# A change to a kernel

A Trainium2 kernel in raw Bass. Each change is traced through the code before it is run; then its result is given, and at the end why.

## The kernel

This version passes the check below. Parts that the changes do not touch are left out, as marked.

~~~python
import numpy as np
import concourse.bass as bass
from concourse import mybir
from concourse.bass import ds
from contextlib import ExitStack
F32 = mybir.dt.float32
F16 = mybir.dt.float16
I32 = mybir.dt.int32
U32 = mybir.dt.uint32
ALU = mybir.AluOpType
ACT = mybir.ActivationFunctionType
AX = mybir.AxisListType
def early_fusion_layer(nc: bass.Bass, x, txt, w_emb, b_emb, pos, cls, w_qkv, b_qkv, gate_w, gate_bias,
                       w1, w2, w3, w1s, w2s, w3s, out):
    NS, CH, IMG, _ = x.shape
    NW, D = txt.shape[1], txt.shape[2]
    PATCH = 16
    SIDE = IMG // PATCH
    NP = SIDE * SIDE
    T = NP + 1 + NW
    NE, _, FI = w1.shape
    TOPK = 2
    DM, DT = 128, D - 128
    KC = CH * PATCH * PATCH // 128
    IC = FI // 128
    EPS = 1e-5
    SCALE = float(D) ** -0.5
    LIMIT = 10.0
    SILU_LIMIT = float(LIMIT / (1.0 + np.exp(-LIMIT)))
    G = 4
# ... lines 31 to 45 stand in the diff
            return ctx.enter_context(nc.sbuf_tensor(name, shape, dt))
        def sem(name):
            return ctx.enter_context(nc.semaphore(name))
# ... lines 49 to 53 left out
        ident16 = sb("ident16", [128, 128], F16)
        before = sb("before", [128, 128], F16)
# ... lines 56 to 58 left out
        logits = sb("logits", [128, NS * NE])
        mhalf = sb("mhalf", [128, G])
# ... lines 61 to 67 stand in the diff
            words = cols if dt != F16 else (cols + 1) // 2
            ap = arena[:, at:at + words]
            assert at + words <= ARENA, (at, words, ARENA)
            return (ap if dt == F32 else ap.bitcast(dt)), at + words
# ... lines 72 to 115 left out
        EQ = 8
# ... lines 117 to 122 left out
        zrow = emb[:, e0 + 5 * D:e0 + 6 * D].bitcast(F16)
        e0 += 6 * D
# ... lines 125 to 154 stand in the diff
            a, o = carve(o, NR)
            rt.append(a)
        best, o = carve(o, 8 * NS)
        best = best.rearrange("p (k t) -> p k t", k=8)
        mask16, o = carve(o, NR, F16)
        small, o = carve(o, 6 * NE)
# ... lines 161 to 175 stand in the diff
        const_ready = sem("const_ready")
        wemb_in, x_in0, x_in1, pos_in, txt_in, wq_in, gate_in = map(
            sem, ("wemb_in", "x_in0", "x_in1", "pos_in", "txt_in", "wq_in", "gate_in"))
        cls_sum, cls_row, pos_sum = sem("cls_sum"), sem("cls_row"), sem("pos_sum")
        x_patch = sem("x_patch")
        patch_t, patch_a, patch_v = sem("patch_t"), sem("patch_a"), sem("patch_v")
        emb_done, tok_a, tok_v = sem("emb_done"), sem("tok_a"), sem("tok_v")
        tok_t, tok_h = sem("tok_t"), sem("tok_h")
# ... lines 184 to 191 left out
        vc_full, vc_free = sem("vc_full"), sem("vc_free")
        s_full, max_ready, exp_done = sem("s_full"), sem("max_ready"), sem("exp_done")
        hi_ready, lo_ready, rows_out = sem("hi_ready"), sem("lo_ready"), [sem("rows_out0"), sem("rows_out1")]
        zero_out, idz_out = sem("zero_out"), sem("idz_out")
        e_abs, e_exp, mask_ready, rank_done, slots_ready, btab_ready = map(
            sem, ("e_abs", "e_exp", "mask_ready", "rank_done", "slots_ready", "btab_ready"))
        btab_shared = sem("btab_shared")
        ids_out, ids_in = sem("ids_out"), sem("ids_in")
# ... lines 200 to 214 stand in the diff
        UCOLS = [2 * FI, 2 * FI, IC * D]
        SHARED_W = [w1s, w3s, w2s]
        ROUTED_W = [w1, w3, w2]
# ... lines 218 to 226 left out
        for g in range(NG + 2):
            if g + 1 < NG:
                TR += [("xm", g + 1), ("xt", g + 1)]
            if 0 <= g - 1 < NG:
                TR += [("p", g - 1)]
# ... lines 232 to 237 stand in the diff
                VC += [("v", g, 0), ("v", g, 1)]
# ... lines 239 to 244 stand in the diff
        def _(sp):
            def load_unit(u):
# ... lines 247 to 249 left out
                src = SHARED_W[m] if e == NE else ROUTED_W[m][e]
                done = stage_in[u % 2]
# ... lines 252 to 276 left out
            for k in range(2):
                b1 = b_qkv[k * D:(k + 1) * D].rearrange("(p a) -> p a", a=1)
                sp.dma_start(bq[:, 2 * k:2 * k + 1], b1[0:DM, :]).then_inc(wq_in, 16)
                sp.dma_start(bq[0:DT, 2 * k + 1:2 * k + 2], b1[DM:D, :]).then_inc(wq_in, 16)
            sp.dma_start(gw_m, gate_w[0:DM, :]).then_inc(gate_in, 16)
            sp.dma_start(gw_t[0:DT, :], gate_w[DM:D, :]).then_inc(gate_in, 16)
            sp.dma_start(gbias[0:T, :], gate_bias.partition_broadcast(T)).then_inc(gate_in, 16)
            sp.wait_ge(cls_sum, 1)
# ... lines 285 to 300 stand in the diff
                if g < NG:
# ... lines 302 to 304 left out
                if g >= 2:
# ... lines 306 to 372 stand in the diff
                eng.wait_ge(patch_t, NPT // 2)
            P = SIDE * HALF
# ... lines 375 to 377 left out
        def _(pool):
            IO = bass.IndirectOffsetOnAxis
            links = [0]
            def link(ins):
                links[0] += 1
                ins.then_inc(pool_link, 1)
                pool.wait_ge(pool_link, links[0])
# ... lines 385 to 388 left out
            for m in (identf, ident16):
                pool.affine_select(out=m[:, :], in_=m[:, :], compare_op=ALU.not_equal, fill=1.0, base=0,
                                   pattern=[[-1, 128]], channel_multiplier=1).then_inc(const_ready, 1)
            pool.memset(zrow[:, :], 0.0).then_inc(const_ready, 1)
            pool.affine_select(out=before[:, :], in_=ones16[:, :], compare_op=ALU.is_gt, fill=0.0, base=0,
                               pattern=[[1, 128]], channel_multiplier=-1).then_inc(const_ready, 1)
            pool.memset(mhalf[:, :], -0.5).then_inc(const_ready, 1)
            pool.iota(rankof[:, :], pattern=[[-1, NE]], base=NE, channel_multiplier=0,
# ... lines 397 to 403 stand in the diff
            def unit_max(u):
# ... lines 405 to 421 left out
            for g in range(NG + 2):
# ... lines 423 to 433 left out
                if g >= 2:
                    pool.wait_ge(hi_ready, g - 1)
                    pool.tensor_tensor(rows[0:T, :, D:2 * D], xs[0:T, g % 2, :, :], rows[0:T, :, 0:D],
                                       ALU.subtract).then_inc(lo_ready, 1)
            pool.wait_ge(slots_ready, 1)
# ... lines 439 to 494 stand in the diff
        @block.scalar
        def _(act):
            def unit_hi(u):
# ... lines 498 to 500 left out
                at = w_at(e, m)
                act.activation(W16[:, at:at + n], stage[:, u % 2, 0:n], ACT.Copy,
                               scale=wscale[:, 3 * e + m:3 * e + m + 1]).then_inc(w_hi, 1)
# ... lines 504 to 544 left out
            for g in range(NG + 2):
# ... lines 546 to 582 left out
                if g >= 2:
                    bank = use_ready(act, "sm", g - 2)
                    act.activation(xsT[:, 0, :], banks[:, bank, 0:G * T], ACT.Copy).then_inc(tr_free, 1)
                    bank = use_ready(act, "st", g - 2)
                    act.activation(xsT[0:DT, 1, :], banks[0:DT, bank, 0:G * T], ACT.Copy).then_inc(tr_free, 1)
                    bank = use_ready(act, "gate", g - 2)
                    act.activation(logits[0:T, (g - 2) * G * NE:(g - 1) * G * NE], banks[0:T, bank, 0:G * NE],
                                   ACT.Copy, scale=1.0 / XSC).then_inc(tr_free, 1)
            act.wait_ge(e_abs, 1)
            act.activation(rt[1][0:T, :], rt[0][0:T, :], ACT.Exp).then_inc(e_exp, 1)
# ... lines 593 to 642 stand in the diff
            pe.wait_ge(const_ready, 1)
            def patch_transposes(f):
                pe.wait_ge(x_patch, CH * (f + 1))
                for n in range(f * 2 * KC, (f + 1) * 2 * KC):
# ... lines 647 to 649 left out
                    for w in range(3):
                        mm = pe.transpose(banks[:, n % 2, w * SIDE * HALF:(w + 1) * SIDE * HALF],
# ... lines 652 to 714 left out
            for g in range(NG + 2):
# ... lines 716 to 756 left out
                if g >= 2:
# ... lines 758 to 762 left out
                    for s in range(G):
                        cols = slice(s * T, (s + 1) * T)
                        dst = banks[0:T, bank, s * NE:(s + 1) * NE]
                        pe.matmul(dst, xsT[:, 0, cols], gw_m, start=True, stop=False)
                        mm = pe.matmul(dst, xsT[0:DT, 1, cols], gw_t[0:DT, :], start=False, stop=True)
                    mm.then_inc(tr_full, 1)
            pe.wait_ge(mask_ready, 1)
            pe.matmul(banks[0:T, 4, 0:NR], before[0:T, 0:T], mask16[0:T, :], start=True, stop=True)
# ... lines 771 to 799 stand in the diff
                        lo = W16[:, ds(at + 2 * FI, 128)]
                        pe.matmul(dst, hi, xT[:, q, 0, :], start=True, stop=False)
                        pe.matmul(dst, hi, xT[:, q, 1, :], start=False, stop=False)
                        pe.matmul(dst, lo, xT[:, q, 0, :], start=False, stop=False)
# ... lines 804 to 836 stand in the diff
            pe.wait_ge(w_lo, NU)
# ... lines 838 to 859 stand in the diff
            def link(ins):
                links[0] += 1
                ins.then_inc(dve_link, 1)
                dve.wait_ge(dve_link, links[0])
# ... lines 864 to 1054 left out
            def over_t(a, n=T):
                return a[0:n, :].unsqueeze(1).to_broadcast([n, NS, NE])
# ... lines 1057 to 1062 stand in the diff
                link(dve.tensor_tensor(tmp, biased, over_e(best[:, 0, :]), ALU.is_equal))
                link(dve.tensor_tensor(tmp, tmp, over_t(rankof), ALU.mult))
# ... lines 1065 to 1068 left out
                if k == 0:
                    link(dve.scalar_tensor_tensor(biased, pick, -3e38, biased, ALU.mult, ALU.add))
            link(dve.tensor_tensor(best[R, 4, :], best[R, 2, :], best[R, 3, :], ALU.add))
# ... lines 1072 to 1078 stand in the diff
            link(dve.tensor_copy(a, banks[:, 5, 0:NR]))
            n = 1
            while n < NS:
                dve.tensor_copy(b[:, 0:n * NE], a[:, 0:n * NE])
                link(dve.tensor_tensor(b[:, n * NE:], a[:, n * NE:], a[:, 0:(NS - n) * NE], ALU.add))
                a, b = b, a
# ... lines 1085 to 1092 stand in the diff
            while n < NE:
                dve.tensor_copy(c1[:, 0:n], c0[:, 0:n])
                link(dve.tensor_tensor(c1[:, n:], c0[:, n:], c0[:, 0:NE - n], ALU.add))
# ... lines 1096 to 1113 stand in the diff
                                              ALU.is_ge, ALU.add))
            dve.tensor_copy(btab[:, PA:PA + PR], blk[:, 0, :])
            link(dve.memset(bscale[:, :, PA:PA + PR], 0.0))
            for e in range(NE):
                link(dve.tensor_scalar(blk[:, 1, :], blk[:, 0, :], float(e), None, ALU.is_equal))
                for k in range(5):
                    row = bscale[:, k, PA:PA + PR]
# ... lines 1121 to 1178 stand in the diff
        'L0_ffn_w1s', 'L0_ffn_w2s', 'L0_ffn_w3s']
def kernel(**inputs):
# ... lines 1181 to 1186 left out
    for name in _INS:
        a = _np.ascontiguousarray(inputs[name])
        arrays[f"in_{name}"] = a
        args.append(nc.dram_tensor(f"in_{name}", a.shape, _mybir.dt.from_np(a.dtype), kind="ExternalInput").ap())
# ... lines 1191 to 1193 left out
    args.append(nc.dram_tensor("out", (b, tokens, d), _mybir.dt.float32, kind="ExternalOutput").ap())
# ... lines 1195 to 1197 left out
~~~

## The check

Each version is built for the chip and then run in the instruction-level simulator with its race detector on. The run must end, and the outputs must be finite and agree with the reference within bounds. A version can fail by a data race, a semaphore race, a deadlock, NaN or inf, wrong values, a read of memory that it has not written, or a refusal by the build. The simulator fills memory that was never written with NaN and refuses most reads of bytes that still belong to an earlier tile. The race detector takes semaphore waits and drains, with what follows from them, as order. Queue order serves between TensorE's matmuls and transposes, except in the row-tile case below; on another engine it does not order a compute instruction's write after an earlier compute instruction's read, whatever the distance. It also counts as data races, when nothing orders them, two engines on one PSUM bank and 32-partition quadrant, reads included; two matmuls from different row tiles of one tiling mode into one bank and quadrant; and two Pool instructions in which different Q7 cores both read or both write the same 16 partitions, the cores being counted from each operand's start partition. A wait on an engine's compute instruction covers its earlier compute instructions. Most reads of SBUF or PSUM bytes last written under another tensor's name are refused, padding included.

## Change 1, to the kernel above

~~~diff
--- before.py
+++ after.py
@@ -31,15 +31,19 @@
     NG = NS // G
     XSC = 2.0 ** 11
     HSC = 2.0 ** 9
+    BW, SUB = 256, 2
     HALF = NS // 2
-    PA = -(-HALF * T // 128)
-    PR = (NS * T * TOPK + NE * 127) // 128
-    NPOS = PA + PR + PA
-    GAP = PA * 128 - HALF * T
-    xrows = nc.dram_tensor("xrows", [2 * PA * 128, 2 * D], F16).ap()
-    yshared = nc.dram_tensor("yshared", [2 * PA * 128, D], F32).ap()
-    yrouted = nc.dram_tensor("yrouted", [PR * 128, D], F32).ap()
-    slot_token = nc.dram_tensor("slot_token", [128 * PR, 1], I32).ap()
+    NTOK = NS * T
+    PS = -(-NTOK // BW)
+    PA = 8
+    PB = PS - PA
+    PR = (NTOK * TOPK + NE * (BW - 1)) // BW
+    NPOS = PS + PR
+    NSUB = PR * SUB
+    xrows = nc.dram_tensor("xrows", [PS * BW, 2 * D], F16).ap()
+    yshared = nc.dram_tensor("yshared", [PS * BW, D], F32).ap()
+    yrouted = nc.dram_tensor("yrouted", [PR * BW, D], F32).ap()
+    slot_table = nc.dram_tensor("slot_table", [128 * NSUB, 2], I32).ap()
     ctx = ExitStack()
     with ctx:
         def sb(name, shape, dt=F32):
@@ -61,7 +65,8 @@
         gbias = sb("gbias", [128, NE])
         btab = sb("btab", [128, NPOS + 2], I32)
         bscale = sb("bscale", [128, 5, NPOS + 2])
-        token_slot = sb("token_slot", [128, NS], I32)
+        yscale = sb("yscale", [128, NPOS, SUB])
+        pairs = sb("pairs", [128, NS, TOPK, 2])
         ARENA = 13200
         arena = sb("arena", [128, ARENA])
         def carve(at, cols, dt=F32):
@@ -125,30 +130,27 @@
         xpatch = emb[:, e0:e0 + CH * PATCH * IMG].rearrange("p (c w v) -> p c w v", c=CH, w=SIDE)
         assert e0 + CH * PATCH * IMG <= (NE * WE - EMB) // 2
         o = 0
-        xrow, o = carve(o, 2 * 2 * D, F16)
-        xT, o = carve(o, 2 * 4 * 128, F16)
-        HC = IC // 2
-        HW_ = HC * 128
+        xrow, o = carve(o, 2 * SUB * 2 * D, F16)
+        xT, o = carve(o, 2 * 4 * BW, F16)
+        ND = 3
+        HC = IC // ND
+        HW_ = HC * BW
         act_s, o = carve(o, 2 * HW_)
-        act_t, o = carve(o, 2 * HW_)
         act_h, o = carve(o, 2 * HW_)
-        hhi, o = carve(o, 4 * HW_, F16)
-        hlo, o = carve(o, 4 * HW_, F16)
-        ysb, o = carve(o, 2 * D)
-        yin, o = carve(o, 4 * 3 * D)
-        gidx, o = carve(o, 2)
-        tidx, o = carve(o, 8)
-        xrow = xrow.rearrange("p (r c) -> p r c", r=2)
+        hhi, o = carve(o, ND * HW_, F16)
+        hlo, o = carve(o, ND * HW_, F16)
+        ysb, o = carve(o, 2 * SUB * D)
+        yin, o = carve(o, 2 * G * D)
+        gidx, o = carve(o, 2 * SUB)
+        xrow = xrow.rearrange("p (r s c) -> p r s c", r=2, s=SUB)
         xT = xT.rearrange("p (r k c) -> p r k c", r=2, k=4)
         act_s = act_s.rearrange("p (r c) -> p r c", r=2)
-        act_t = act_t.rearrange("p (r c) -> p r c", r=2)
         act_h = act_h.rearrange("p (r c) -> p r c", r=2)
-        hhi = hhi.rearrange("p (q r c) -> p q r c", q=2, r=2)
-        hlo = hlo.rearrange("p (q r c) -> p q r c", q=2, r=2)
-        ysb = ysb.rearrange("p (r c) -> p r c", r=2)
-        yin = yin.rearrange("p (t k d) -> p t k d", t=4, k=3)
+        hhi = hhi.rearrange("p (r c) -> p r c", r=ND)
+        hlo = hlo.rearrange("p (r c) -> p r c", r=ND)
+        ysb = ysb.rearrange("p (r s d) -> p r s d", r=2, s=SUB)
+        yin = yin.rearrange("p (r g d) -> p r g d", r=2, g=G)
         gidx = gidx.bitcast(U32)
-        tidx = tidx.bitcast(U32)
         NR = NS * NE
         rt = []
         for _ in range(7):
@@ -161,15 +163,14 @@
         small = small.rearrange("p (k e) -> p k e", k=6)
         blk, o = carve(o, 2 * PR)
         blk = blk.rearrange("p (k b) -> p k b", k=2)
-        ids, o = carve(o, PR)
-        ids = ids.bitcast(I32)
+        ids, o = carve(o, 2 * NSUB)
+        ids = ids.rearrange("p (b k) -> p b k", k=2)
         slots, o = carve(o, 2 * NS)
         slots = slots.bitcast(I32).rearrange("p (k t) -> p k t", k=2)
         pidx, o = carve(o, 2 * NS)
         pidx = pidx.bitcast(I32).rearrange("p (k t) -> p k t", k=2)
         tmpi, o = carve(o, 2 * NS)
         tmpi = tmpi.bitcast(I32).rearrange("p (k t) -> p k t", k=2)
-        wts = sb("wts", [128, 2, NS])
         rankof = sb("rankof", [128, NE])
         iotab = sb("iotab", [128, PR])
         banks = ctx.enter_context(nc.psum_tensor("banks", [128, 8, 512], F32))
@@ -200,15 +201,15 @@
         xrow_in = [sem("xrow_in0"), sem("xrow_in1")]
         xrow_got = [sem("xrow_got0"), sem("xrow_got1")]
         xt_full, xt_ready = sem("xt_full"), sem("xt_ready")
-        gu_full, g_used, u_used = sem("gu_full"), sem("g_used"), sem("u_used")
+        gu_full = sem("gu_full")
         silu_ready, clamp_ready, hid_ready = sem("silu_ready"), sem("clamp_ready"), sem("hid_ready")
         hhi_ready, hlo_ready = sem("hhi_ready"), sem("hlo_ready")
         y_full, y_ready = sem("y_full"), sem("y_ready")
         y_out = [sem("y_out0"), sem("y_out1")]
-        gidx_ready, tidx_ready = sem("gidx_ready"), sem("tidx_ready")
-        yin_in = [sem(f"yin_in{k}") for k in range(4)]
-        yin_got = [sem(f"yin_got{k}") for k in range(4)]
-        ysum1, ysum2, tile_done = sem("ysum1"), sem("ysum2"), sem("tile_done")
+        gidx_ready, yscale_ready = sem("gidx_ready"), sem("yscale_ready")
+        yin_in = [sem("yin_in0"), sem("yin_in1")]
+        shared_added, first_added = sem("shared_added"), sem("first_added")
+        second_added = [sem(f"second_added{j}") for j in range(NS // G)]
         out_done = sem("out_done")
         UNITS = [(e, m) for e in [NE] + list(range(NE)) for m in range(3)]
         NU = len(UNITS)
@@ -232,6 +233,8 @@
             if 0 <= g - 2 < NG:
                 TR += [("sm", g - 2), ("st", g - 2), ("gate", g - 2)]
         TRNO = {u: n for n, u in enumerate(TR)}
+        def n_of(c, r):
+            return ND * c + r
         VC = []
         for g in range(NG + 1):
             if g < NG:
@@ -239,6 +242,12 @@
             if g >= 1:
                 VC += [("c", g - 1, 0), ("c", g - 1, 1)]
         VCNO = {u: n for n, u in enumerate(VC)}
+        LOADS_AT = {}
+        for j in range(2, NG):
+            last = -(-(j + 1) * G * T // BW) - 1
+            LOADS_AT.setdefault(max(last, PA - 1) + PR if last >= PA else PA + PR - 2, []).append(j)
+        ADD_AT = {j: c + 2 for c, js in LOADS_AT.items() for j in js}
+        ZERO_DMAS = -(-(PS * BW - NTOK) // 128)
         NPT = 2 * KC * 2
         block = ctx.enter_context(nc.Block())
         @block.sync
@@ -285,16 +294,17 @@
             sp.dma_start(h[NP:NP + 1, :, :], row0[0:1, 2 * D:3 * D].unsqueeze(1).to_broadcast([1, NS, D])
                          ).then_inc(cls_row, 16)
             sp.wait_ge(const_ready, 3)
-            sp.dma_start(xrows[HALF * T:PA * 128, :], zrow[0:GAP, :]).then_inc(zero_out, 16)
-            sp.dma_start(xrows[PA * 128 + HALF * T:2 * PA * 128, :], zrow[0:GAP, :]).then_inc(zero_out, 16)
-            sp.dma_start(slot_token.rearrange("(p b) a -> p (b a)", p=128), zrow[:, 0:2 * PR].bitcast(I32)
+            for at in range(NTOK, PS * BW, 128):
+                n = min(128, PS * BW - at)
+                sp.dma_start(xrows[at:at + n, :], zrow[0:n, :]).then_inc(zero_out, 16)
+            sp.dma_start(slot_table.rearrange("(p b) a -> p (b a)", p=128), zrow[:, 0:4 * NSUB].bitcast(I32)
                          ).then_inc(idz_out, 16)
             for u in range(2, UNITS_EMB + 1):
                 load_unit(u)
             def store_rows(g):
                 sp.wait_ge(hi_ready, g + 1)
                 sp.wait_ge(lo_ready, g + 1)
-                at = g * G * T + (GAP if g >= NG // 2 else 0)
+                at = g * G * T
                 sp.dma_start(xrows[at:at + G * T, :].rearrange("(g t) d -> t g d", g=G), rows[0:T, :, :]
                              ).then_inc(rows_out[g % 2], 16)
             for g in range(NG + 2):
@@ -306,67 +316,62 @@
                     store_rows(g - 2)
             for k in range(2):
                 sp.wait_ge(rows_out[k], 16 * (NG // 2))
-            sp.wait_ge(zero_out, 32)
+            sp.wait_ge(zero_out, 16 * ZERO_DMAS)
             def load_rows(c, i=0):
                 if c >= 2:
                     sp.wait_ge(xt_full, c - 1 + 2 * i)
-                sp.dma_start(xrow[:, c % 2, :], xrows[ds((c + 2 * i) * 128, 128), :]).then_inc(xrow_in[c % 2], 16)
+                at = (c - (PR if c >= PA else 0) + 2 * i) * BW
+                sp.dma_start(xrow[:, c % 2, :, :], xrows[ds(at, BW), :].rearrange("(s p) d -> p s d", s=SUB)
+                             ).then_inc(xrow_in[c % 2], 16)
             def store_y(c, i=0):
-                sp.wait_ge(y_ready, c + 1 + 2 * i)
+                sp.wait_ge(y_ready, SUB * (c + 1 + 2 * i))
                 if PA <= c < PA + PR:
-                    rows_of_y = yrouted[ds((c - PA + 2 * i) * 128, 128), :]
+                    rows_of_y = yrouted[ds((c - PA + 2 * i) * BW, BW), :]
                 else:
-                    rows_of_y = yshared[ds((c - (PR if c >= PA else 0) + 2 * i) * 128, 128), :]
-                sp.dma_start(rows_of_y, ysb[:, c % 2, :]).then_inc(y_out[c % 2], 16)
+                    rows_of_y = yshared[ds((c - (PR if c >= PA else 0) + 2 * i) * BW, BW), :]
+                sp.dma_start(rows_of_y.rearrange("(s p) d -> p s d", s=SUB), ysb[:, c % 2, :, :]
+                             ).then_inc(y_out[c % 2], 16)
+            def load_y(j):
+                last = -(-(j + 1) * G * T // BW) - 1
+                last += PR if last >= PA else 0
+                sp.wait_ge(y_out[0], 16 * (last // 2 + 1))
+                sp.wait_ge(y_out[1], 16 * ((last + 1) // 2))
+                if j >= 2:
+                    sp.wait_ge(shared_added, j - 1)
+                sp.dma_start(yin[0:T, j % 2, :, :], yshared[j * G * T:(j + 1) * G * T, :]
+                             .rearrange("(g t) d -> t g d", g=G)).then_inc(yin_in[j % 2], 16)
+            def store_out(j):
+                sp.wait_ge(second_added[j], 16 * G)
+                src = h[:, G * j:G * j + G, :]
+                dst = out[G * j:G * j + G, :, :]
+                sp.dma_start(dst[:, 1:NP + 1, :].rearrange("b t d -> t b d"), src[0:NP, :, :]).then_inc(out_done, 16)
+                sp.dma_start(dst[:, 0:1, :].rearrange("b t d -> t b d"), src[NP:NP + 1, :, :]).then_inc(out_done, 16)
+                sp.dma_start(dst[:, NP + 1:T, :].rearrange("b t d -> t b d"), src[NP + 1:T, :, :]).then_inc(out_done, 16)
             for c in range(4):
                 load_rows(c)
-            with sp.Fori(0, (PA - 5) // 2) as i:
+            with sp.Fori(0, (PA - 4) // 2) as i:
                 for s in range(2):
                     load_rows(4 + s, i)
                     store_y(s, i)
-            load_rows(PA - 1)
-            store_y(PA - 5)
             for c in range(PA - 4, PA):
                 store_y(c)
-            with sp.Fori(0, (PR - 2) // 2) as i:
+            load_y(0)
+            load_y(1)
+            with sp.Fori(0, (PR - 4) // 2) as i:
                 for s in range(2):
                     store_y(PA + s, i)
-            def load_y(t, k, gap):
-                sp.wait_ge(tile_done, t - 3)
-                sp.dma_start(yin[0:T, k, 0, :], yshared[ds(t * T + gap, T), :]).then_inc(yin_in[k], 16)
-            def store_out(t):
-                sp.wait_ge(tile_done, t + 4)
-                src = h[:, ds(t, 4), :]
-                dst = out[ds(t, 4), :, :]
-                sp.dma_start(dst[:, 1:NP + 1, :].rearrange("b t d -> t b d"), src[0:NP, :, :]).then_inc(out_done, 16)
-                sp.dma_start(dst[:, 0:1, :].rearrange("b t d -> t b d"), src[NP:NP + 1, :, :]).then_inc(out_done, 16)
-                sp.dma_start(dst[:, NP + 1:T, :].rearrange("b t d -> t b d"), src[NP + 1:T, :, :]).then_inc(out_done, 16)
-            def y_stored(c, i=0):
-                sp.wait_ge(y_out[0], 16 * (c // 2 + 1 + i))
-                sp.wait_ge(y_out[1], 16 * ((c - 1) // 2 + 1 + i))
-            L0 = PA + PR - 2
-            store_y(L0)
-            store_y(L0 + 1)
-            y_stored(L0 + 1)
-            for k in range(4):
-                sp.dma_start(yin[0:T, k, 0, :], yshared[k * T:(k + 1) * T, :]).then_inc(yin_in[k], 16)
-            NJ = (PA - 1) // 2
-            with sp.Fori(1, NJ) as j:
-                for s in range(2):
-                    store_y(L0 + 2 + s, j - 1)
-                y_stored(L0 + 1, j)
-                for k in range(4):
-                    load_y(4 * j + k, k, (j // 4) * GAP)
-                store_out(4 * (j - 1))
-            for c in range(L0 + 2 * NJ, NPOS):
-                store_y(c)
-            sp.wait_ge(y_out[0], 16 * ((NPOS + 1) // 2))
-            sp.wait_ge(y_out[1], 16 * (NPOS // 2))
-            for t in range(4 * NJ, NS):
-                load_y(t, t % 4, GAP)
-            for t in range(4 * (NJ - 1), NS, 4):
-                store_out(t)
-            sp.wait_ge(out_done, 48 * NS // 4)
+            store_y(PA + PR - 4)
+            load_rows(PA + PR + 1)
+            store_y(PA + PR - 3)
+            for c in range(PA + PR + 2, NPOS + 4):
+                if c < NPOS:
+                    load_rows(c)
+                store_y(c - 4)
+                for j in LOADS_AT.get(c - 4, []):
+                    load_y(j)
+            for j in range(NG):
+                store_out(j)
+            sp.wait_ge(out_done, 48 * NG)
         def patches_apart(eng, copy, f, c):
             eng.wait_ge(x_in0 if f == 0 else x_in1, 16 * HALF)
             if f == 1:
@@ -397,7 +402,7 @@
                       allow_small_or_imprecise_dtypes=True).then_inc(const_ready, 1)
             pool.iota(iotab[:, :], pattern=[[1, PR]], base=0, channel_multiplier=0,
                       allow_small_or_imprecise_dtypes=True).then_inc(const_ready, 1)
-            pool.iota(token_slot[:, :], pattern=[[HALF * T + GAP, 2], [T, HALF]], base=0,
+            pool.iota(pairs.bitcast(I32)[:, :, :, 0], pattern=[[T, NS], [0, TOPK]], base=0,
                       channel_multiplier=1).then_inc(const_ready, 1)
             pool.iota(btab[:, :], pattern=[[0, NPOS + 2]], base=NE, channel_multiplier=0).then_inc(const_ready, 1)
             pool.wait_ge(const_ready, 9)
@@ -439,56 +444,44 @@
             pool.wait_ge(idz_out, 16)
             for t in range(NS):
                 for k in range(TOPK):
-                    pool.indirect_dma_start(out=slot_token, out_offset=IO(pidx.bitcast(U32)[0:T, k, t:t + 1], 0),
-                                            in_=token_slot[0:T, t:t + 1], in_offset=None).then_inc(ids_out, 16)
+                    pool.indirect_dma_start(out=slot_table, out_offset=IO(pidx.bitcast(U32)[0:T, k, t:t + 1], 0),
+                                            in_=pairs.bitcast(I32)[0:T, t, k, :], in_offset=None).then_inc(ids_out, 16)
             pool.wait_ge(ids_out, 16 * NS * TOPK)
-            pool.dma_start(ids, slot_token.rearrange("(p b) a -> p (b a)", p=128)).then_inc(ids_in, 16)
+            pool.dma_start(ids.bitcast(I32), slot_table.rearrange("(p b) a -> p b a", p=128)).then_inc(ids_in, 16)
             pool.wait_ge(ids_in, 16)
             for k in range(2):
                 pool.wait_ge(rows_out[k], 16 * (NG // 2))
-            pool.wait_ge(zero_out, 32)
+            pool.wait_ge(zero_out, 16 * ZERO_DMAS)
             def gather_rows(c, i=0):
                 q = c % 2
                 pool.wait_ge(xt_full, c - 1 + 2 * i)
-                pool.tensor_copy(gidx[:, q:q + 1], ids.bitcast(U32)[:, ds(c - PA + 2 * i, 1)]).then_inc(gidx_ready, 1)
+                pool.tensor_copy(gidx[:, SUB * q:SUB * (q + 1)],
+                                 ids.bitcast(U32)[:, ds(SUB * (c - PA) + 2 * SUB * i, SUB), 0]).then_inc(gidx_ready, 1)
                 pool.compute_val(c - PA + 1 + 2 * i)
                 pool.wait_ge(ids_in, 16)
                 pool.wait_ge(gidx_ready, c - PA + 1 + 2 * i)
-                pool.indirect_dma_start(out=xrow[:, q, :], out_offset=None, in_=xrows,
-                                        in_offset=IO(gidx[:, q:q + 1], 0)).then_inc(xrow_got[q], 16)
-            def load_rows(c, i=0):
-                pool.wait_ge(xt_full, c - 1 + 2 * i)
-                pool.dma_start(xrow[:, c % 2, :], xrows[ds((c - PR + 2 * i) * 128, 128), :]
-                               ).then_inc(xrow_got[c % 2], 16)
-            def gather_y(t, k):
-                pool.tensor_copy(tidx[0:T, 2 * k:2 * k + 2], slots.bitcast(U32)[0:T, :, ds(t, 1)]
-                                 .rearrange("p k a -> p (k a)")).then_inc(tidx_ready, 1)
-                pool.compute_val(t + 1)
-                pool.wait_ge(slots_ready, 1)
-                pool.wait_ge(tidx_ready, t + 1)
-                for n in range(TOPK):
-                    pool.indirect_dma_start(out=yin[0:T, k, 1 + n, :], out_offset=None, in_=yrouted,
-                                            in_offset=IO(tidx[0:T, 2 * k + n:2 * k + n + 1], 0)).then_inc(yin_got[k], 16)
+                for u in range(SUB):
+                    pool.indirect_dma_start(out=xrow[:, q, u, :], out_offset=None, in_=xrows,
+                                            in_offset=IO(gidx[:, SUB * q + u:SUB * q + u + 1], 0)
+                                            ).then_inc(xrow_got[q], 16)
             with pool.Fori(0, PR // 2) as i:
                 for s in range(2):
                     gather_rows(PA + s, i)
-            load_rows(PA + PR)
-            for s in range(2):
-                load_rows(PA + PR + 1 + s)
+            for u in range(SUB):
+                pool.wait_ge(xt_full, PA + PR - 1)
+                pool.dma_start(xrow[:, (PA + PR) % 2, u, :], xrows[(PA * SUB + u) * 128:(PA * SUB + u + 1) * 128, :]
+                               ).then_inc(xrow_got[(PA + PR) % 2], 16)
             pool.wait_ge(y_out[0], 16 * ((PA + PR + 1) // 2))
             pool.wait_ge(y_out[1], 16 * ((PA + PR) // 2))
-            for k in range(4):
-                gather_y(k, k)
-            NJ = (PA - 1) // 2
-            with pool.Fori(1, NJ) as j:
-                for s in range(2):
-                    load_rows(PA + PR + 1 + s, j)
-                for k in range(4):
-                    pool.wait_ge(tile_done, 4 * j + k - 3)
-                    gather_y(4 * j + k, k)
-            for t in range(4 * NJ, NS):
-                pool.wait_ge(tile_done, t - 3)
-                gather_y(t, t % 4)
+            for first, last in ((0, 2), (2, 4), (4, 5), (5, 6), (6, 7), (7, 8)):
+                pool.wait_ge(shared_added, last)
+                for n in range(TOPK):
+                    if n == 1:
+                        pool.wait_ge(first_added, 16 * G * last)
+                    for t in range(G * first, G * last):
+                        pool.indirect_dma_start(out=h[0:T, t, :], out_offset=None, in_=yrouted,
+                                                in_offset=IO(slots.bitcast(U32)[0:T, n, t:t + 1], 0),
+                                                compute_op=ALU.add).then_inc(second_added[t // G] if n else first_added, 16)
         def use_ready(eng, kind, g):
             eng.wait_ge(tr_full, TRNO[kind, g] + 1)
             return 5 + TRNO[kind, g] % 3
@@ -593,50 +586,50 @@
             act.preload_act_table(ACT.Silu)
             def xt_evac(c, i=0):
                 act.wait_ge(xt_full, c + 1 + 2 * i)
-                act.activation(xT[:, c % 2, :, :], banks[:, 6 + c % 2, 0:256].bitcast(F16)
+                act.activation(xT[:, c % 2, :, :], banks[:, 6 + c % 2, :].bitcast(F16)
                                .rearrange("p (k c) -> p k c", k=4), ACT.Copy).then_inc(xt_ready, 1)
             def y_evac(c, i=0):
                 act.wait_ge(y_full, c + 1 + 2 * i)
                 if c >= 2:
                     act.wait_ge(y_out[c % 2], 16 * (c // 2 + i))
-                act.activation(ysb[:, c % 2, :], banks[:, 4 + c % 2, 0:D], ACT.Copy,
-                               scale=bscale[:, 4, ds(c + 2 * i, 1)]).then_inc(y_ready, 1)
+                for u in range(SUB):
+                    act.activation(ysb[:, c % 2, u, :], banks[:, 4 + u, 0:D], ACT.Copy,
+                                   scale=yscale[:, ds(c + 2 * i, 1), u]).then_inc(y_ready, 1)
             def step(c, i=0):
-                for r in range(2):
-                    n = 2 * c + r + 4 * i if type(i) is not int else 2 * c + r
-                    if r and type(i) is not int:
+                loop = type(i) is not int
+                for r in range(ND):
+                    n = ND * c + r + 2 * ND * i
+                    if r and loop:
                         act.compute_val(n + 1)
                         act.wait_ge(e_exp, 1)
                     act.wait_ge(gu_full, n + 1)
-                    act.activation(act_s[:, r, :], banks[:, r, 0:HW_], ACT.Silu,
+                    act.activation(act_s[:, n_of(c, r) % 2, :], banks[:, n_of(c, r) % 2, 0:HW_], ACT.Silu,
                                    scale=bscale[:, 0, ds(c + 2 * i, 1)]).then_inc(silu_ready, 1)
-                    if r == 0:
-                        if c + 1 < NPOS:
-                            xt_evac(c + 1, i)
-                        if c >= 2:
-                            y_evac(c - 2, i)
+                    if r == 1 and c + 1 < NPOS:
+                        xt_evac(c + 1, i)
                     if r:
                         act.wait_ge(e_exp, 1)
                     act.wait_ge(hid_ready, n + 1)
-                    act.activation(hhi[:, c % 2, r, :], act_h[:, r, :], ACT.Copy,
+                    act.activation(hhi[:, r, :], act_h[:, n_of(c, r) % 2, :], ACT.Copy,
                                    scale=bscale[:, 3, ds(c + 2 * i, 1)]).then_inc(hhi_ready, 1)
+                    if r == 1 and c >= 1:
+                        y_evac(c - 1, i)
             act.wait_ge(btab_shared, 1)
             xt_evac(0)
-            step(0)
-            step(1)
-            with act.Fori(0, (PA - 3) // 2) as i:
+            for c in range(4):
+                step(c)
+            with act.Fori(0, (PA - 4) // 2) as i:
                 for s in range(2):
-                    step(2 + s, i)
-            step(PA - 1)
+                    step(4 + s, i)
             act.wait_ge(btab_ready, 1)
+            act.wait_ge(yscale_ready, 1)
             with act.Fori(0, PR // 2) as i:
                 for s in range(2):
                     step(PA + s, i)
-            with act.Fori(0, (PA - 1) // 2) as i:
+            with act.Fori(0, (PB - 1) // 2) as i:
                 for s in range(2):
                     step(PA + PR + s, i)
             step(NPOS - 1)
-            y_evac(NPOS - 2)
             y_evac(NPOS - 1)
         @block.tensor
         def _(pe):
@@ -771,29 +764,32 @@
             pe.matmul(banks[:, 5, 0:NR], ones16[0:T, :], mask16[0:T, :], start=True, stop=True).then_inc(rank_done, 1)
             def row_transposes(c, i=0):
                 q = c % 2
-                if c < PA:
-                    pe.wait_ge(xrow_in[q], 16 * (c // 2 + 1 + i))
+                if PA <= c <= PA + PR:
+                    pe.wait_ge(xrow_got[q], 16 * SUB * ((c - PA) // 2 + 1 + i))
                 else:
-                    pe.wait_ge(xrow_got[q], 16 * (c // 2 - (PA + 1 - q) // 2 + 1 + i))
+                    pe.wait_ge(xrow_in[q], 16 * (len([p for p in range(q, c + 1, 2) if not PA <= p <= PA + PR]) + i))
                 if c >= 2:
                     pe.wait_ge(xt_ready, c - 1 + 2 * i)
-                dst = banks[:, 6 + q, 0:256].bitcast(F16)
-                for k in range(2):
-                    pe.transpose(dst[:, k * 128:(k + 1) * 128], xrow[:, q, k * D:k * D + DM], ident16[:, :])
-                    for part in range(2):
-                        mm = pe.transpose(dst[64 * part:64 * part + 64, (2 + k) * 128:(3 + k) * 128],
-                                          xrow[:, q, k * D + DM:(k + 1) * D], ident16[:, :])
+                dst = banks[:, 6 + q, :].bitcast(F16)
+                for u in range(SUB):
+                    for k in range(2):
+                        pe.transpose(dst[:, k * BW + u * 128:k * BW + (u + 1) * 128],
+                                     xrow[:, q, u, k * D:k * D + DM], ident16[:, :])
+                        for part in range(2):
+                            at = (2 + k) * BW + u * 128
+                            mm = pe.transpose(dst[64 * part:64 * part + 64, at:at + 128],
+                                              xrow[:, q, u, k * D + DM:(k + 1) * D], ident16[:, :])
                 mm.then_inc(xt_full, 1)
-            def up_half(c, i, r, base):
+            def up_third(c, i, r, base):
                 q = c % 2
-                n = 2 * c + r + 4 * i
-                pe.wait_ge(xt_ready, c + 1 + 2 * i)
-                if c >= 1:
-                    pe.wait_ge(silu_ready, n - 1)
-                    pe.wait_ge(clamp_ready, n - 1)
+                n = ND * c + r + 2 * ND * i
+                if r == 0:
+                    pe.wait_ge(xt_ready, c + 1 + 2 * i)
+                if n_of(c, r) >= 2:
+                    pe.wait_ge(hid_ready, n - 1)
                 for k in range(HC):
                     for m in range(2):
-                        dst = banks[:, 2 * m + r, k * 128:(k + 1) * 128]
+                        dst = banks[:, 2 * m + n_of(c, r) % 2, k * BW:(k + 1) * BW]
                         at = base + m * WU + (HC * r + k) * 128
                         hi = W16[:, ds(at, 128)]
                         tails = W16[:, ds(at + FI, 128)]
@@ -804,33 +800,34 @@
                         pe.matmul(dst, tails, xT[:, q, 2, :], start=False, stop=False)
                         mm = pe.matmul(dst, tails, xT[:, q, 3, :], start=False, stop=True)
                 mm.then_inc(gu_full, 1)
-            def down_half(c, i, r, base):
-                q = c % 2
-                n = 2 * c + r + 4 * i
-                pe.wait_ge(hlo_ready, n + 1)
-                if r == 0 and c >= 2:
-                    pe.wait_ge(y_ready, c - 1 + 2 * i)
+            def down_third(c, i, r, base):
+                pe.wait_ge(hlo_ready, ND * c + r + 1 + 2 * ND * i)
+                if r == 0 and c >= 1:
+                    pe.wait_ge(y_ready, SUB * (c + 2 * i))
                 for k in range(HC):
                     at = base + 2 * WU + (HC * r + k) * D
                     hi = W16[:, ds(at, D)]
                     lo = W16[:, ds(at + IC * D, D)]
-                    dst = banks[:, 4 + q, 0:D]
-                    cols = slice(k * 128, (k + 1) * 128)
-                    first, last = r == 0 and k == 0, r == 1 and k == HC - 1
-                    pe.matmul(dst, hhi[:, q, r, cols], hi, start=first, stop=False)
-                    pe.matmul(dst, hhi[:, q, r, cols], lo, start=False, stop=False)
-                    mm = pe.matmul(dst, hlo[:, q, r, cols], hi, start=False, stop=last)
-                if r == 1:
+                    first, last = r == 0 and k == 0, r == ND - 1 and k == HC - 1
+                    for u in range(SUB):
+                        dst = banks[:, 4 + u, 0:D]
+                        cols = slice(k * BW + u * 128, k * BW + (u + 1) * 128)
+                        pe.matmul(dst, hhi[:, r, cols], hi, start=first, stop=False)
+                        pe.matmul(dst, hlo[:, r, cols], hi, start=False, stop=False)
+                        mm = pe.matmul(dst, hhi[:, r, cols], lo, start=False, stop=last)
+                if r == ND - 1:
                     mm.then_inc(y_full, 1)
             def step(c, i, up, down):
-                up_half(c, i, 0, up)
+                up_third(c, i, 0, up)
+                if down is not None:
+                    down_third(c - 1, i, 1, down)
+                up_third(c, i, 1, up)
                 if c + 1 < NPOS:
                     row_transposes(c + 1, i)
                 if down is not None:
-                    down_half(c - 1, i, 0, down)
-                up_half(c, i, 1, up)
-                if down is not None:
-                    down_half(c - 1, i, 1, down)
+                    down_third(c - 1, i, 2, down)
+                up_third(c, i, 2, up)
+                down_third(c, i, 0, up)
             def expert_at(p):
                 return pe.value_load(btab[0:1, ds(p, 1)], min_val=0, max_val=NE) * WE
             shared = NE * WE
@@ -838,22 +835,24 @@
             row_transposes(0)
             step(0, 0, shared, None)
             step(1, 0, shared, shared)
-            with pe.Fori(0, (PA - 3) // 2) as i:
+            with pe.Fori(0, (PA - 4) // 2) as i:
                 for s in range(2):
                     step(2 + s, i, shared, shared)
+            step(PA - 2, 0, shared, shared)
             step(PA - 1, 0, shared, shared)
             pe.wait_ge(btab_ready, 1)
             with pe.Fori(0, PR // 2) as i:
-                for s in range(2):
-                    step(PA + s, i, expert_at(PA + s + 2 * i), expert_at(PA + s - 1 + 2 * i))
+                before_, here, next_ = (expert_at(PA + k + 2 * i) for k in (-1, 0, 1))
+                step(PA, i, here, before_)
+                step(PA + 1, i, next_, here)
             step(PA + PR, 0, shared, expert_at(PA + PR - 1))
-            with pe.Fori(0, (PA - 3) // 2) as i:
+            with pe.Fori(0, (PB - 3) // 2) as i:
                 for s in range(2):
                     step(PA + PR + 1 + s, i, shared, shared)
             step(NPOS - 2, 0, shared, shared)
             step(NPOS - 1, 0, shared, shared)
-            down_half(NPOS - 1, 0, 0, shared)
-            down_half(NPOS - 1, 0, 1, shared)
+            down_third(NPOS - 1, 0, 1, shared)
+            down_third(NPOS - 1, 0, 2, shared)
         @block.vector
         def _(dve):
             links = [0]
@@ -1057,6 +1056,7 @@
             scores = by_tile(rt[0])
             biased, first, second, tmp = by_tile(rt[1]), by_tile(rt[2]), by_tile(rt[3]), by_tile(rt[4])
             dve.wait_ge(gate_in, 48)
+            dve.wait_ge(const_ready, 9)
             link(dve.tensor_tensor(biased, scores, over_t(gbias), ALU.add))
             for k, pick in enumerate((first, second)):
                 link(dve.tensor_reduce(best[R, 0, :], biased, axis=AX.X, op=ALU.max))
@@ -1072,7 +1072,7 @@
             link(dve.tensor_scalar(best[R, 4, :], best[R, 4, :], 1e-6, None, ALU.max))
             link(dve.reciprocal(best[R, 4, :], best[R, 4, :]))
             for k in range(2):
-                dve.tensor_tensor(wts[R, k, :], best[R, 2 + k, :], best[R, 4, :], ALU.mult)
+                dve.tensor_tensor(pairs[R, :, k, 1], best[R, 2 + k, :], best[R, 4, :], ALU.mult)
             dve.tensor_tensor(mask16[R, :], rt[2][R, :], rt[3][R, :], ALU.add).then_inc(mask_ready, 1)
             dve.wait_ge(rank_done, 1)
             a, b = rt[4], rt[5]
@@ -1085,8 +1085,9 @@
                 n *= 2
             total, nblk, end, start = small[:, 0, :], small[:, 1, :], small[:, 2, :], small[:, 3, :]
             link(dve.tensor_tensor(b, a, banks[:, 5, 0:NR], ALU.subtract))
-            link(dve.tensor_scalar(total.bitcast(I32), a[:, (NS - 1) * NE:], 127.0, None, ALU.add))
-            link(dve.tensor_scalar(total.bitcast(I32), total.bitcast(I32), 7, None, ALU.logical_shift_right))
+            link(dve.tensor_scalar(total.bitcast(I32), a[:, (NS - 1) * NE:], float(BW - 1), None, ALU.add))
+            link(dve.tensor_scalar(total.bitcast(I32), total.bitcast(I32), BW.bit_length() - 1, None,
+                                   ALU.logical_shift_right))
             link(dve.tensor_copy(nblk, total.bitcast(I32)))
             c0, c1 = nblk, end
             n = 1
@@ -1096,18 +1097,17 @@
                 c0, c1 = c1, (small[:, 4, :] if n == 1 else small[:, 5, :])
                 n *= 2
             link(dve.tensor_tensor(start, c0, nblk, ALU.subtract))
-            link(dve.tensor_scalar(total, start, 128.0, None, ALU.mult))
+            link(dve.tensor_scalar(total, start, float(BW), None, ALU.mult))
             link(dve.tensor_tensor(a[R, :], b[R, :], banks[R, 4, 0:NR], ALU.add))
             link(dve.tensor_tensor(by_tile(a), by_tile(a), over_t(total), ALU.add))
             for k, pick in enumerate((first, second)):
                 link(dve.tensor_tensor(by_tile(b), by_tile(a), pick, ALU.mult))
                 link(dve.tensor_reduce(best[R, 5 + k, :], by_tile(b), axis=AX.X, op=ALU.add))
             link(dve.tensor_copy(slots[R, :, :], best[R, 5:7, :]))
-            shift = PR.bit_length() - 1
-            assert PR == 1 << shift
-            link(dve.tensor_scalar(pidx[R, :, :], slots[R, :, :], 127, shift, ALU.bitwise_and, ALU.logical_shift_left))
+            link(dve.tensor_scalar(pidx[R, :, :], slots[R, :, :], 127, None, ALU.bitwise_and))
             link(dve.tensor_scalar(tmpi[R, :, :], slots[R, :, :], 7, None, ALU.logical_shift_right))
-            dve.tensor_tensor(pidx[R, :, :], pidx[R, :, :], tmpi[R, :, :], ALU.bitwise_or).then_inc(slots_ready, 1)
+            dve.scalar_tensor_tensor(pidx[R, :, :], pidx[R, :, :], float(NSUB), tmpi[R, :, :], ALU.mult, ALU.add
+                                     ).then_inc(slots_ready, 1)
             link(dve.tensor_scalar(blk[:, 0, :], iotab[:, :], start[:, 1:2], None, ALU.is_ge))
             for e in range(2, NE):
                 link(dve.scalar_tensor_tensor(blk[:, 0, :], iotab[:, :], start[:, e:e + 1], blk[:, 0, :],
@@ -1121,58 +1121,49 @@
                     ins = dve.scalar_tensor_tensor(row, blk[:, 1, :], d5[:, k, e:e + 1], row, ALU.mult, ALU.add)
                     if k == 4:
                         link(ins)
-            dve.memset(best[:, 7, 0:1], 0.0).then_inc(btab_shared, 1)
-            dve.memset(best[:, 7, 1:2], 0.0).then_inc(btab_ready, 1)
+            dve.tensor_copy(yscale[:, :, :], bscale[:, 4, 0:NPOS].unsqueeze(2).to_broadcast([128, NPOS, SUB])
+                            ).then_inc(btab_shared, 1)
+            dve.memset(best[:, 7, 0:1], 0.0).then_inc(btab_ready, 1)
             def step(c, i=0):
-                for r in range(2):
-                    n = 2 * c + r + 4 * i
+                for r in range(ND):
+                    n = ND * c + r + 2 * ND * i
+                    q = n_of(c, r) % 2
                     p = ds(c + 2 * i, 1)
                     dve.wait_ge(gu_full, n + 1)
-                    dve.tensor_scalar(act_t[:, r, :], banks[:, 2 + r, 0:HW_], bscale[:, 1, p], bscale[:, 2, p],
+                    dve.tensor_scalar(act_h[:, q, :], banks[:, 2 + q, 0:HW_], bscale[:, 1, p], bscale[:, 2, p],
                                       ALU.min, ALU.max).then_inc(clamp_ready, 1)
                     dve.wait_ge(silu_ready, n + 1)
                     dve.wait_ge(clamp_ready, n + 1)
-                    if c >= 1:
-                        dve.wait_ge(hhi_ready, n - 1)
-                    dve.scalar_tensor_tensor(act_h[:, r, :], act_s[:, r, :], SILU_LIMIT, act_t[:, r, :],
+                    dve.scalar_tensor_tensor(act_h[:, q, :], act_s[:, q, :], SILU_LIMIT, act_h[:, q, :],
                                              ALU.min, ALU.mult).then_inc(hid_ready, 1)
                     dve.wait_ge(hid_ready, n + 1)
                     dve.wait_ge(hhi_ready, n + 1)
-                    if c >= 2:
-                        dve.wait_ge(y_full, c - 1 + 2 * i)
-                    dve.scalar_tensor_tensor(hlo[:, c % 2, r, :], act_h[:, r, :], bscale[:, 3, p],
-                                             hhi[:, c % 2, r, :], ALU.mult, ALU.subtract).then_inc(hlo_ready, 1)
-            def combine(t, k):
-                dve.wait_ge(yin_in[k], 4 * (t - k) + 16)
-                dve.wait_ge(yin_got[k], 8 * (t - k) + 32)
-                dve.scalar_tensor_tensor(yin[R, k, 0, :], yin[R, k, 1, :], wts[R, 0, ds(t, 1)], yin[R, k, 0, :],
-                                         ALU.mult, ALU.add).then_inc(ysum1, 1)
-                dve.wait_ge(ysum1, t + 1)
-                dve.scalar_tensor_tensor(yin[R, k, 0, :], yin[R, k, 2, :], wts[R, 1, ds(t, 1)], yin[R, k, 0, :],
-                                         ALU.mult, ALU.add).then_inc(ysum2, 1)
-                dve.wait_ge(ysum2, t + 1)
-                row = h[R, ds(t, 1), :].rearrange("p a d -> p (a d)")
-                dve.tensor_tensor(row, row, yin[R, k, 0, :], ALU.add).then_inc(tile_done, 1)
+                    dve.scalar_tensor_tensor(hlo[:, r, :], act_h[:, q, :], bscale[:, 3, p],
+                                             hhi[:, r, :], ALU.mult, ALU.subtract).then_inc(hlo_ready, 1)
+            def add_shared(j):
+                dve.wait_ge(yin_in[j % 2], 16 * (j // 2 + 1))
+                dve.tensor_tensor(h[R, G * j:G * j + G, :], h[R, G * j:G * j + G, :], yin[R, j % 2, :, :], ALU.add
+                                  ).then_inc(shared_added, 1)
             step(0)
             step(1)
-            with dve.Fori(0, (PA - 3) // 2) as i:
+            with dve.Fori(0, (PA - 2) // 2) as i:
                 for s in range(2):
                     step(2 + s, i)
-            step(PA - 1)
+            dve.wait_ge(ids_in, 16)
+            dve.tensor_tensor(yscale[:, PA:PA + PR, :], bscale[:, 4, PA:PA + PR].unsqueeze(2)
+                              .to_broadcast([128, PR, SUB]), ids[:, :, 1].rearrange("p (b s) -> p b s", s=SUB), ALU.mult
+                              ).then_inc(yscale_ready, 1)
             with dve.Fori(0, PR // 2) as i:
                 for s in range(2):
                     step(PA + s, i)
-            step(PA + PR)
-            step(PA + PR + 1)
-            NJ = (PA - 1) // 2
-            with dve.Fori(1, NJ) as j:
-                for s in range(2):
-                    step(PA + PR + s, j)
-                    for k in range(2):
-                        combine(4 * (j - 1) + 2 * s + k, 2 * s + k)
-            step(NPOS - 1)
-            for t in range(4 * (NJ - 1), NS):
-                combine(t, t % 4)
+            added = 0
+            for c in range(PA + PR, NPOS):
+                step(c)
+                while added < NG and (added < 2 or ADD_AT[added] <= c):
+                    add_shared(added)
+                    added += 1
+            for j in range(added, NG):
+                add_shared(j)
     return nc
 _INS = ['x', 'txt', 'L0_tok_W_emb', 'L0_tok_b_emb', 'L0_tok_pos_embedding', 'L0_tok_cls_token', 'L0_attn_W_qkv',
         'L0_attn_b_qkv', 'L0_ffn_gate_w', 'L0_ffn_gate_bias', 'L0_ffn_w1', 'L0_ffn_w2', 'L0_ffn_w3',
~~~

### Trace

1. Hunks in order.
- Constants: 256-row positions (BW, SUB=2), PS/PA/PB/PR, new DRAM sizes, `slot_table` holding (token, weight).
- Tensors `yscale` and `pairs` replace `token_slot` and `wts`.
- Arena: `act_t` and `tidx` go, hidden buffers become ND=3, `yin` becomes [2, G].
- Semaphores: `g_used`, `u_used`, `tidx_ready`, `ysum*`, `tile_done` and `yin_got` go; `yscale_ready`, `shared_added`, `first_added` and `second_added` come.
- Host tables `LOADS_AT` and `ADD_AT`.
- SP: zero fill, row loads, stores, `load_y`, `store_out`.
- Pool: scatter of pairs, two gathers per position, accumulating gathers into `h`.
- ACT, PE and DVE: steps in thirds; DVE routing arithmetic and `add_shared`.

2. Sizes. The hard-coded `(7, 8)` gives NG=8, NS=32. The 64-partition tail transposes give D=192. The old assertion that PR is a power of two, with PA odd, fits T=97, NE=16 (6208+2032 over 128 is 64). `HW_` filling at most a bank with ND=3 fits IC=6, HC=2. These are inferred, since the shapes are not printed. If they hold, NTOK=3104, PS=13, PA=8, PB=5, PR=10288//256=40, NPOS=53, NSUB=80, and the counts below rest on these guessed shapes.

3. Does the arena fit? In words: 768+1024+1024+1024+768+768+768+1536+4=7684. Adding rt 3584, best 256, mask16 256, small 96, blk 80, ids 160 and three index tables of 64 gives 12308, below 13200. Aliasing with the earlier phase's carvings stands in lines left out.

4. Zero fill: 224 rows, two DMAs (128, 96), so ZERO_DMAS=2 and the count is again 32. `zrow[:, 0:4 * NSUB]` takes 320 of 384 F16 columns, or 160 I32 per partition, which matches 80x2.

5. Slot mapping: `pidx` = (slot & 127)*80 + (slot >> 7), below 10240 and so exact in fp32. It is read back as p, b, and b = 2*block+u. `yrouted` is stored as `"(s p) d -> p s d"`, row block*256+u*128+p, the same slot. At most 40 blocks arise. Padding slots carry token 0 and weight 0. The last `pairs` weight write precedes the instruction that raises `slots_ready`, so Pool's wait covers it.

6. Is `yscale` overwritten under ACT? DVE copies it before `btab_shared`, then rewrites 8..47 after step 7 and `ids_in`. ACT uses entry 8 first in step 9, after `yscale_ready`; step 8 evacuates entry 7. The ranges are disjoint. `ids` does not depend on any FFN step, so that wait closes no cycle.

7. PE banks. n=3c+r, and the loop adds 6i, which keeps the parity. `up_third` n writes banks n%2 and 2+n%2 after `hid_ready >= n-1`, meaning hid n-2 finished; that instruction itself followed silu n-2 and clamp n-2. Each half-bank group completes before the next `start` clears bits in its bank. Banks 4 and 5 each hold one open group, started once at r=0, k=0. The Trainium skill's PSUM page says that a second first-matmul flag in a bank would spoil an open group; none falls there. `down_third(c,0)` waits `y_ready >= 2c`, both evacuations of c-1.

8. Is the single-buffered `hhi[:, r]` overwritten while PE reads it? down(c-1,0), down(c-1,1) and down(c-1,2) each precede up(c,0), up(c,1), up(c,2) in PE order. ACT and DVE both wait `gu_full >= 3c+r+1` before writing hhi or hlo. Covered. For xT, `xt_evac(c+1)` follows `gu_full >= 3c+2`, past every read of c-1.

9. `act_h[q]` is clamped into while hlo n-2 read it on the same DVE queue. Queue order would not serve. At n-1 DVE waits `clamp_ready >= n`, on an instruction later than hlo n-2, which orders it. The ACT reader of n-2 was covered by `hhi_ready >= n-1`. For `act_s`, ACT waited `hid_ready >= n-1` before hhi n-2.

10. Row loads. Pool gathers c=8: `xt_full >= 7`, two DMAs, 32 counts. PE asks 32*((c-8)//2+1+i): c=8 gives 32; the loop's last trip, parameter 10 with i=19, gives 672. Pool makes 20 even gathers plus the pair for 48, also 672. SP loads 49..52; PE asks 5, 5, 6, 6 completions on `xrow_in`, matching loads 1,3,5,7 and 0,2,4,6 before them. The full count is required each time, and a next load waits for the transposes that consumed the former.

11. Could SP, ACT and PE deadlock at the tail? SP loads 49 after store 44 (`xt_full >= 48`, in step 46), then stores 45, loads 50, stores 46, and runs load_y(2), (3), (4). load_y(2) needs `shared_added >= 1`, which DVE raises after step 48. Step 48 needs rows 48 and 49, both already issued; ACT's y_evac(47) needs store 45, issued. DVE then adds 0 and 1, and 2, 3, 4 as their loads arrive. LOADS_AT is 46:[2,3,4], 49:[5], 50:[6], 52:[7]; ADD_AT is 48,48,48,51,52,54. Add 5 after step 51 needs store 49, evacuated in step 50. Add 7 falls after the loop. No cycle is found.

12. `y_out` counts: load_y(5), last=49, asks 25 and 25 stores; load_y(7), last=52, asks 27 and 26. Both equal the stores of that parity. ACT's y_evac waits make stores of one parity sequential, so a partial count cannot pass for an earlier store.

13. Accumulation into `h`: Pool waits 24 stores on each parity, exactly positions 0..47. For (0,2): `shared_added >= 2`, eight first adds, then `first_added >= 128`, all eight. For (2,4), 256 after sixteen. The DMA page warns that an accumulate loses a write landing between its read and write; both orders onto the same bytes are closed by full counts. SP stores group j after `second_added[j] >= 64`, its four second adds. DVE's later adds touch other groups.

14. New operands: scatter source `pairs[0:T, t, k, :]` is two contiguous words; gather-with-add is issued from Pool, where DMA accumulate belongs. Whether the builder takes `compute_op` with `in_offset`, and `bitcast` on the handle `pairs`, the Trainium skill does not say.

15. Weighing: no race, wrong index or cycle was found. The riskiest new access is the pair of accumulating gathers into `h`, closed by `pool.wait_ge(first_added, 16 * G * last)` and `second_added`. What remains is builder acceptance and unseen arena aliasing. A pass is forecast.

Verdict before the run: it passes the check (chance of passing: 77 in 100).

### Result

The version passed the check.

## Why change 1 passed

A near version failed with a data race:

~~~text
RaceCondition: Single-core race (core 0)
WRITE(arena) without proper synchronization with prior op READ(arena) that updates y_out1 to 16, but this WRITE only waited on y_out1 >= 0. The prior op is SDMA packets on HWDGE queue of SP (qSPDynamicHW) engines 0,1,2,3,4,5,6,7,8,9,10,11,12,13,14,15 (#130 on engine 0).
Prior Instruction I-279 :  SP DMACopy out=[dt.float32@yshared_set:R[SP_tmp_277][[192, 128], [24576, 2], [1, 192]], R64[SP_bcreg1_lo:SP_bcreg1_hi]] in=[dt.float32@arena_set+5760:[[13200, 128], [192, 2], [1, 192]], R64[SP_bcreg1_lo:SP_bcreg1_hi]] queue=qSPDynamicHW mode=Copy oob_is_err=True cce_op=AluOpType.bypass single_packet=False ant_dge_precooked=True  update:S[y_out1]+=16
[cut]
~~~

From that version to this one (the hunks that bear on the fault; 7 others are left out):

~~~diff
--- before.py
+++ after.py
@@ -612,9 +617,9 @@
             act.wait_ge(btab_shared, 1)
             xt_evac(0)
-            step(0)
-            step(1)
-            with act.Fori(0, (PA - 2) // 2) as i:
+            for c in range(4):
+                step(c)
+            with act.Fori(0, (PA - 4) // 2) as i:
                 for s in range(2):
-                    step(2 + s, i)
+                    step(4 + s, i)
             act.wait_ge(btab_ready, 1)
             act.wait_ge(yscale_ready, 1)
~~~

The easiest break is the reuse of `ysb[:, c % 2]` by ACT while SP's store of it is still reading. `y_evac` guards this with `if c >= 2:` and `act.wait_ge(y_out[c % 2], 16 * (c // 2 + i))`, but `c` is the Python parameter, so one test settles every trip of a `Fori`.

In the near version the ACT loop began at `step(2 + s, i)`. Step 2 calls `y_evac(1, i)`, which emits no wait on `y_out` on any trip. At i=1 that call evacuates position 3 into the slot that position 1's store reads. The message fits: a store from arena word 5760 (5376+384, the odd `ysb` slot) raises `y_out1` to 16, and the write waited only on `y_out1 >= 0`. The writer's name is cut, but among the printed lines only `y_evac` writes `ysb`, and this evacuation is the first to reuse the odd slot.

Here `for c in range(4): step(c)` is peeled and the loop starts at `step(4 + s, i)`. Its evacuations are `y_evac(3, i)` and `y_evac(4, i)`, both guarded. Position 3+2i waits for 16*(1+i), every earlier odd store.

The rule comes from the check: a wait must order the write after the read. The Trainium skill's DMA page agrees that only the full semaphore count shows a DMA finished.

The trace in hindsight. The forecast was right. Step 12 came nearest: "ACT's y_evac waits make stores of one parity sequential". It is true here, but the step did not test `if c >= 2:` against the loop's static parameter, which is where the near version broke. Step 15 named the accumulating gathers as riskiest instead. 

Step 2's shapes were a guess. The message's 192 and 13200 agree with D and the arena, and its 5760 is the sum before `ysb` (768+1024+1024+1024+768+768=5376) plus one slot of 384.

The pass settles step 14's builder doubts, since the version built, and step 3's aliasing doubt over lines left out, for the simulator only.

To carry over. When a helper called inside a hardware loop emits a wait under a test of its static parameter, check the loop's first parameter: enough steps must be peeled that the test holds for every trip that reuses a buffer, or the reuse must be ordered in another way, such as a wait emitted outside the test.
